# Conditioned linear layer and top-2 mixture-of-experts MLP, both with residuals

A Trainium2 kernel in raw Bass, and a series of changes to it. Each change is traced through the code, then its result is given.

The kernel handles four batches of 512 tokens; each batch runs 24 steps, eight for the shared MLP and sixteen for its two chosen experts. Most operands are split into a float32r high part, by ScalarE, and a low part, by VectorE or GpSimd, and TensorE multiplies the parts. Each step computes gate and up sums in alternating banks of `g_ps` and `u_ps`, forms the hidden tile in place in `u_ps`, and adds the down product into `o_ps` two steps behind. Meanwhile the next batch's first layer is mixed in `l0_ps[:, 0]` and multiplied at step 13. The last three down products go to banks that are free by then, and counting semaphores order engines and DMAs.

## The reference

~~~python
import numpy as np
import jax
import jax.numpy as jnp
def _softmax(x, axis=-1):
    return jax.nn.softmax(x, axis=axis)
def _gelu(x):
    return jax.nn.gelu(x, approximate=True)
def _silu(x):
    return jax.nn.silu(x)
def _sigmoid(x):
    return jax.nn.sigmoid(x)
def _layernorm(x, axis=-1, eps=1e-05):
    m = jnp.mean(x, axis=axis, keepdims=True)
    v = jnp.var(x, axis=axis, keepdims=True)
    return (x - m) / jnp.sqrt(v + eps)
def _scatter_add(tgt, idx, src, axis=0):
    return tgt.at[idx].add(src)
def _segment_sum(src, seg, n):
    return jax.ops.segment_sum(src, seg, n)
kernel_name = 'mk_cond_resid_d2_seqx_r4_bbf4a2'
def setup_inputs(seed: int=0):
    np.random.seed(seed)
    _w = jnp.asarray
    def _rec_inputs():
        import jax
        import jax.numpy as jnp
        _rk = jax.random.key(seed)
        x = 7.22e-05 + 1 * jax.random.normal(jax.random.fold_in(_rk, 1), (4, 512, 256), jnp.float32)
        _lenS = 512 - jax.random.randint(jax.random.fold_in(_rk, 7), (4,), 0, max(1, 512 // 4) + 1, jnp.int32)
        _lenS2 = 512 - jax.random.randint(jax.random.fold_in(_rk, 8), (4,), 0, max(1, 512 // 4) + 1, jnp.int32)
        cond_8 = jax.random.uniform(jax.random.fold_in(_rk, 11), (4, 8), jnp.float32, 0.0, 0.999837)
        return (x, cond_8)
    x, cond_8 = _rec_inputs()
    def _L0_cond_setup():
        import jax, jax.numpy as jnp
        import numpy as np
        key = jax.random.key(seed)
        k1, k2, k3, k4, k5 = jax.random.split(key, 5)
        B, N, T, O, G = (32, 64, 256, 256, 8)
        x = jax.random.normal(k1, (B, N, T), dtype=jnp.float32)
        y = jax.random.uniform(k2, (B, G), dtype=jnp.float32)
        weight = jax.random.normal(k3, (G, O, T), dtype=jnp.float32) * (1.0 / np.sqrt(T))
        mask = jax.random.uniform(k4, (O, T), dtype=jnp.float32)
        bias = jax.random.normal(k5, (O,), dtype=jnp.float32)
        return {'x': x, 'y': y, 'weight': weight, 'mask': mask, 'bias': bias}
    _L0_cond_all = _L0_cond_setup()
    _L0_cond_in = {k: v for k, v in _L0_cond_all.items() if k in ('weight', 'mask', 'bias')}
    del _L0_cond_all
    def _L1_cond_setup():
        import jax, jax.numpy as jnp
        import numpy as np
        TOP_K = 2
        NUM_MOE_LAYERS = 12
        def _gemma_mlp(x, gate_w, up_w, down_w):
            g = jnp.einsum('bsh,hi->bsi', x, gate_w)
            u = jnp.einsum('bsh,hi->bsi', x, up_w)
            return jnp.einsum('bsi,ih->bsh', jax.nn.gelu(g, approximate=True) * u, down_w)
        key = jax.random.key(seed)
        ks = jax.random.split(key, 8)
        B, S, H, I, E = (32, 64, 256, 1024, 8)
        std = 0.02
        return {'x': jax.random.normal(ks[0], (B, S, H), jnp.float32), 'router_logits': jax.random.normal(ks[1], (B, E), jnp.float32), 'skill_gate': jax.random.normal(ks[2], (E, H, I), jnp.float32) * std, 'skill_up': jax.random.normal(ks[3], (E, H, I), jnp.float32) * std, 'skill_down': jax.random.normal(ks[4], (E, I, H), jnp.float32) * std, 'shared_gate': jax.random.normal(ks[5], (H, I), jnp.float32) * std, 'shared_up': jax.random.normal(ks[6], (H, I), jnp.float32) * std, 'shared_down': jax.random.normal(ks[7], (I, H), jnp.float32) * std}
    _L1_cond_all = _L1_cond_setup()
    _L1_cond_in = {k: v for k, v in _L1_cond_all.items() if k in ('skill_gate', 'skill_up', 'skill_down', 'shared_gate', 'shared_up', 'shared_down')}
    del _L1_cond_all
    return {'x': x, 'cond_8': cond_8, 'L0_cond_weight': _L0_cond_in['weight'], 'L0_cond_mask': _L0_cond_in['mask'], 'L0_cond_bias': _L0_cond_in['bias'], 'L1_cond_skill_gate': _L1_cond_in['skill_gate'], 'L1_cond_skill_up': _L1_cond_in['skill_up'], 'L1_cond_skill_down': _L1_cond_in['skill_down'], 'L1_cond_shared_gate': _L1_cond_in['shared_gate'], 'L1_cond_shared_up': _L1_cond_in['shared_up'], 'L1_cond_shared_down': _L1_cond_in['shared_down']}
def reference(x, cond_8, L0_cond_weight, L0_cond_mask, L0_cond_bias, L1_cond_skill_gate, L1_cond_skill_up, L1_cond_skill_down, L1_cond_shared_gate, L1_cond_shared_up, L1_cond_shared_down):
    import jax
    import jax.numpy as jnp
    def _L0_cond_ref(x, y, weight, mask, bias):
        import jax, jax.numpy as jnp
        import numpy as np
        masked_w = weight * mask[None, :, :]
        w_bot = jnp.einsum('bg,got->bot', y, masked_w)
        return jnp.einsum('bnt,bot->bno', x, w_bot) + bias
    def _L1_cond_ref(x, router_logits, skill_gate, skill_up, skill_down, shared_gate, shared_up, shared_down):
        import jax, jax.numpy as jnp
        import numpy as np
        TOP_K = 2
        NUM_MOE_LAYERS = 12
        def _gemma_mlp(x, gate_w, up_w, down_w):
            g = jnp.einsum('bsh,hi->bsi', x, gate_w)
            u = jnp.einsum('bsh,hi->bsi', x, up_w)
            return jnp.einsum('bsi,ih->bsh', jax.nn.gelu(g, approximate=True) * u, down_w)
        B = x.shape[0]
        E = skill_gate.shape[0]
        rw = jax.nn.softmax(router_logits.astype(jnp.float32), axis=-1)
        w, sel = jax.lax.top_k(rw, TOP_K)
        w = w / w.sum(axis=-1, keepdims=True)
        w = w.astype(x.dtype)
        scale = 1.0 / NUM_MOE_LAYERS
        w = scale * w + (1.0 - scale) * jax.lax.stop_gradient(w)
        dense_w = jnp.zeros((B, E), x.dtype).at[jnp.arange(B)[:, None], sel].add(w)
        def step(acc, params):
            g, u, d, we = params
            return (acc + we[:, None, None] * _gemma_mlp(x, g, u, d), None)
        out, _ = jax.lax.scan(step, jnp.zeros_like(x), (skill_gate, skill_up, skill_down, dense_w.T))
        out = out + _gemma_mlp(x, shared_gate, shared_up, shared_down)
        return out
    x = x + _L0_cond_ref(x, cond_8, L0_cond_weight, L0_cond_mask, L0_cond_bias)
    x = x + _L1_cond_ref(x, cond_8, L1_cond_skill_gate, L1_cond_skill_up, L1_cond_skill_down, L1_cond_shared_gate, L1_cond_shared_up, L1_cond_shared_down)
    return x
_drawn_inputs = setup_inputs
def setup_inputs(seed=0):
    import zlib
    import numpy as np
    out = dict(_drawn_inputs(seed))
    spreads = {}
    factors = {}
    for name, (base, spread) in spreads.items():
        noise = np.random.default_rng([zlib.crc32(name.encode()), seed]).standard_normal(out[name].shape)
        drawn = base * np.exp(spread * noise) if base else spread * noise
        out[name] = jnp.asarray(drawn.astype(out[name].dtype))
    for name, factor in factors.items():
        out[name] = (out[name] * factor).astype(out[name].dtype)
    return out
~~~

## The kernel

This version passes the check below.

~~~python
from contextlib import ExitStack
import concourse.bass as bass
from concourse import mybir
P = 128
F32 = mybir.dt.float32
F32R = mybir.dt.float32r
U32 = mybir.dt.uint32
ALU = mybir.AluOpType
ACT = mybir.ActivationFunctionType
AX_X = mybir.AxisListType.X
TOP_K = 2
SCALE = 1.0 / 12
LAG = 2
FINAL = 3
FIRST = 3
RAW_SLOTS = 8
RING = 8
H_SLOTS = LAG + 1
SPLIT_LEAD = 4
WARM_UP = 5
L0_STEP = 13
def build(nc, xT, cond, l0_w, l0_mask, experts, shared, outT):
    B, _, HH, T = xT.shape
    G = l0_w.shape[0]
    E, CHUNKS, _, WC = experts.shape
    D = HH * P
    L0C = HH * D
    GATE, UP, DOWN = 0, D, 2 * D
    STEPS = (1 + TOP_K) * CHUNKS
    ECH = TOP_K * CHUNKS
    OUT_PIECES = [(hh, slice(0, T)) for hh in range(HH - 1)] + [(HH - 1, slice(t, t + T // 2)) for t in (0, T // 2)]
    TOPPED = B
    ROUTED_SHIFTED = TOPPED + 1
    assert RAW_SLOTS == CHUNKS == RING and STEPS % 2 == 0 and STEPS % H_SLOTS == 0 and G == E == 8 and FIRST + SPLIT_LEAD + 1 == CHUNKS
    with ExitStack() as ctx:
        def sb(name, shape, dt=F32):
            return ctx.enter_context(nc.sbuf_tensor(name, shape, dt))
        def psum(name, shape):
            return ctx.enter_context(nc.psum_tensor(name, shape, F32))
        def sem(name):
            return ctx.enter_context(nc.semaphore(name))
        cond_row = sb("cond_row", [1, B * E])
        ones = sb("ones", [1, P])
        cond_all = sb("cond_all", [P, B, E])
        top = sb("top", [P, B, 8])
        top_idx = sb("top_idx", [P, B, 8], U32)
        shifted = sb("shifted", [P, B, 8])
        exps = sb("exps", [P, B, 8])
        exp_sum = sb("exp_sum", [P, B])
        exp_rsum = sb("exp_rsum", [P, B])
        probs = sb("probs", [P, B, 8])
        pair_sum = sb("pair_sum", [P, B])
        pair_rsum = sb("pair_rsum", [P, B])
        pair = sb("pair", [P, B, TOP_K])
        pair_rest = sb("pair_rest", [P, B, TOP_K])
        route_w = sb("route_w", [P, B * TOP_K])
        cond_cur = sb("cond_cur", [P, G])
        route_cur = sb("route_cur", [P, TOP_K])
        ident = sb("ident", [P, P])
        ident_r = sb("ident_r", [P, P], F32R)
        l0_raw = sb("l0_raw", [P, G, L0C])
        mask = sb("mask", [P, HH, D + 1])
        l0_first = sb("l0_first", [P, L0C])
        l0_hi = sb("l0_hi", [P, L0C], F32R)
        l0_lo = sb("l0_lo", [P, L0C], F32R)
        x_in = sb("x_in", [P, HH, T])
        x_hi = sb("x_hi", [P, HH, T], F32R)
        x_lo = sb("x_lo", [P, HH, T], F32R)
        x1 = sb("x1", [P, 2 * HH * T])
        x1_hi = sb("x1_hi", [P, 2 * HH * T], F32R)
        x1_lo = sb("x1_lo", [P, 2 * HH * T], F32R)
        raw = sb("raw", [P, RAW_SLOTS, WC])
        sh_hi = sb("sh_hi", [P, CHUNKS, WC], F32R)
        sh_lo = sb("sh_lo", [P, CHUNKS, WC], F32R)
        ex_hi = sb("ex_hi", [P, RING, WC], F32R)
        ex_lo = sb("ex_lo", [P, RING, WC], F32R)
        gelu = sb("gelu", [P, 2, T])
        h_hi = sb("h_hi", [P, H_SLOTS, T], F32R)
        h_lo = sb("h_lo", [P, H_SLOTS, T], F32R)
        out_sb = sb("out_sb", [P, HH, T])
        diag = out_sb[:].rearrange("p h t -> p (h t)").rearrange("p (g m) -> p g m", m=P)
        zeros = h_hi[:, H_SLOTS - 1]
        g_ps = psum("g_ps", [P, 2, T])
        u_ps = psum("u_ps", [P, 2, T])
        o_ps = psum("o_ps", [P, HH, T])
        l0_ps = psum("l0_ps", [P, HH, T])
        FINAL_PS = [l0_ps[:, 0], l0_ps[:, 1, 0:T // 2], g_ps[:, 0, 0:T // 2]]
        l0_acc = l0_ps[:, 0]
        mix_ps = u_ps[:, 1, 0:D]
        idle_ps = g_ps[:, 1]
        cond_ps = l0_ps[:, 0, 0:B * E]
        zeroed = sem("zeroed")
        ident_done = sem("ident_done")
        ident_r_done = sem("ident_r_done")
        diag_done = sem("diag_done")
        mixed = sem("mixed")
        cond_in = sem("cond_in")
        cond_spread = sem("cond_spread")
        cond_ready = sem("cond_ready")
        ones_done = sem("ones_done")
        l0_in = [sem(f"l0_in{g}") for g in range(G)]
        mask_in = [sem(f"mask_in{oh}") for oh in range(HH)]
        x_loaded = [sem(f"x_loaded{hh}") for hh in range(HH)]
        raw_in = [sem(f"raw_in{i}") for i in range(RAW_SLOTS)]
        routed = sem("routed")
        indexed = sem("indexed")
        weighed = sem("weighed")
        exp_done = sem("exp_done")
        cond_picked = sem("cond_picked")
        route_picked = sem("route_picked")
        combined = sem("combined")
        masked = sem("masked")
        l0_hi_done = sem("l0_hi_done")
        l0_lo_done = sem("l0_lo_done")
        x_hi_done = sem("x_hi_done")
        x_lo_done = sem("x_lo_done")
        l0_done = sem("l0_done")
        x1_done = sem("x1_done")
        x1_hi_done = sem("x1_hi_done")
        x1_lo_done = sem("x1_lo_done")
        w_hi_done = sem("w_hi_done")
        w_lo_done = sem("w_lo_done")
        part_hi_done = sem("part_hi_done")
        part_lo_done = sem("part_lo_done")
        g_done = sem("g_done")
        u_done = sem("u_done")
        gelu_done = sem("gelu_done")
        h_done = sem("h_done")
        h_hi_done = sem("h_hi_done")
        h_lo_done = sem("h_lo_done")
        down_done = sem("down_done")
        sum0_done = sem("sum0_done")
        out_done = sem("out_done")
        last_out_done = sem("last_out_done")
        rest_done = sem("rest_done")
        final_done = sem("final_done")
        stored = sem("stored")
        def bias_of(oh):
            return mask[:, oh, D:D + 1]
        def x1_at(t, b, hh):
            at = (b % 2) * (HH * T) + hh * T
            return t[:, bass.ds(at, T)]
        block = ctx.enter_context(nc.Block())
        @block.sync
        def _(sp):
            def load_x_half(b, hh):
                sp.dma_start(x_in[:, hh], xT[bass.ds(b, 1), :, hh].rearrange("a p t -> (a p) t")).then_inc(x_loaded[hh], 16)
            def load_x(b):
                if isinstance(b, int) and b == 1:
                    sp.wait_ge(x_hi_done, HH)
                    sp.wait_ge(x_lo_done, HH)
                else:
                    sp.wait_ge(x1_done, HH * b)
                for hh in range(HH):
                    load_x_half(b, hh)
            def load_l0(g):
                sp.dma_start(l0_raw[:, g], l0_w[g]).then_inc(l0_in[g], 16)
            def load_expert(b, j, e):
                sp.wait_ge(w_lo_done, ECH * b + CHUNKS + j - RAW_SLOTS + 1)
                src = experts[bass.ds(e, 1), j % CHUNKS].rearrange("a p w -> (a p) w")
                sp.dma_start(raw[:, j % RAW_SLOTS], src).then_inc(raw_in[j % RAW_SLOTS], 16)
            def expert_of(b, k):
                return sp.value_load(top_idx[0:1, bass.ds(b, 1), k], min_val=0, max_val=E - 1)
            def batch(b, with_next):
                if with_next and not isinstance(b, int):
                    load_x(b + 1)
                e = expert_of(b, 1)
                for j in range(CHUNKS, ECH):
                    load_expert(b, j, e)
                if with_next:
                    e = expert_of(b + 1, 0)
                    for j in range(CHUNKS):
                        load_expert(b + 1, j, e)
                for i, (hh, tokens) in enumerate(OUT_PIECES):
                    if with_next:
                        sp.wait_ge(out_done, len(OUT_PIECES) * b + i + 2)
                    elif i != 1:
                        sp.wait_ge(last_out_done, i + 1)
                    if with_next or i != 1:
                        dst = outT[bass.ds(b, 1), :, hh, tokens].rearrange("a p t -> (a p) t")
                        sp.dma_start(dst, out_sb[:, hh, tokens]).then_inc(stored, 16)
            sp.sem_inc(stored, 1)
            for g in range(2):
                load_l0(g)
            load_x_half(0, 0)
            for g in range(2, 4):
                load_l0(g)
            load_x_half(0, 1)
            for g in range(4, G):
                load_l0(g)
            for oh in range(HH):
                sp.dma_start(mask[:, oh], l0_mask[oh]).then_inc(mask_in[oh], 16)
            for c in range(CHUNKS):
                sp.dma_start(raw[:, c % RAW_SLOTS], shared[c]).then_inc(raw_in[c % RAW_SLOTS], 16)
            load_x(1)
            sp.wait_ge(indexed, B)
            e = expert_of(0, 0)
            for j in range(CHUNKS):
                load_expert(0, j, e)
            batch(0, True)
            with sp.Fori(1, B - 1) as b:
                batch(b, True)
            batch(B - 1, False)
            sp.wait_ge(stored, 16 * len(OUT_PIECES) * B + 1)
        @block.tensor
        def _(pe):
            def mix_l0(g):
                pe.wait_ge(diag_done, g + 1)
                pe.wait_ge(l0_in[g], 16)
                mm = pe.matmul(mix_ps, diag[:, g], l0_raw[:, g, D:2 * D], start=(g == 0), stop=(g == G - 1))
                if g == G - 1:
                    mm.then_inc(mixed, 1)
            def pass_x():
                pe.wait_ge(ident_r_done, 1)
                for hh in range(HH):
                    pe.wait_ge(x_hi_done, hh + 1)
                    pe.matmul(l0_ps[:, hh], ident_r[:], x_hi[:, hh], start=True, stop=False)
                    pe.wait_ge(x_lo_done, hh + 1)
                    pe.matmul(l0_ps[:, hh], ident_r[:], x_lo[:, hh], start=False, stop=False)
            def first_layer_0():
                for oh in range(HH):
                    pe.wait_ge(l0_hi_done, oh + 1)
                    for x in (x_hi, x_lo):
                        for th in range(HH):
                            at = oh * D + th * P
                            pe.matmul(l0_ps[:, oh], l0_hi[:, at:at + P], x[:, th], start=False, stop=False)
                    pe.wait_ge(l0_lo_done, oh + 1)
                    for th in range(HH):
                        at = oh * D + th * P
                        mm = pe.matmul(l0_ps[:, oh], l0_lo[:, at:at + P], x_hi[:, th], start=False, stop=(th == HH - 1))
                    mm.then_inc(l0_done, 1)
            def first_layer(b):
                pe.wait_ge(l0_hi_done, HH * b + HH)
                pe.wait_ge(l0_lo_done, HH * b + HH)
                for oh in range(HH):
                    for th in range(HH):
                        for w in (l0_hi, l0_lo):
                            if oh == 0 and w is l0_hi:
                                pe.wait_ge(x_hi_done, HH * b + th + 1)
                            at = oh * D + th * P
                            pe.matmul(l0_ps[:, oh], w[:, at:at + P], x_hi[:, th], start=(th == 0 and w is l0_hi), stop=False)
                pe.wait_ge(x_lo_done, HH * b + HH)
                for oh in range(HH):
                    for th in range(HH):
                        at = oh * D + th * P
                        mm = pe.matmul(l0_ps[:, oh], l0_hi[:, at:at + P], x_lo[:, th], start=False, stop=(th == HH - 1))
                    mm.then_inc(l0_done, 1)
            def weights(s):
                if s < CHUNKS:
                    return sh_hi[:, s], sh_lo[:, s]
                return ex_hi[:, (s - CHUNKS) % RING], ex_lo[:, (s - CHUNKS) % RING]
            def gate_up(b, s):
                n = STEPS * b + s
                w_hi, w_lo = weights(s)
                by_parts = isinstance(b, int) and b == 0 and s < FIRST
                if by_parts:
                    pass
                elif s < CHUNKS:
                    pe.wait_ge(w_lo_done, s + 1)
                else:
                    pe.wait_ge(w_lo_done, ECH * b + s + 1)
                gate, up = (g_ps[:, s % 2], GATE), (u_ps[:, s % 2], UP)
                for hh in range(HH):
                    if s == 0:
                        pe.wait_ge(x1_hi_done, HH * b + hh + 1)
                    for (ps, off), free in ((gate, gelu_done), (up, h_lo_done)):
                        if hh == 0 and (not isinstance(n, int) or n >= 2):
                            pe.wait_ge(free, n - 1)
                        at = off + hh * P
                        for w in (w_hi, w_lo):
                            if by_parts and hh == 0:
                                pe.wait_ge(part_hi_done if w is w_hi else part_lo_done, 2 * s + (off == UP) + 1)
                            pe.matmul(ps, w[:, at:at + P], x1_at(x1_hi, b, hh), start=(hh == 0 and w is w_hi), stop=False)
                for (ps, off), done in ((gate, g_done), (up, u_done)):
                    for hh in range(HH):
                        if s == 0 and off == GATE:
                            pe.wait_ge(x1_lo_done, HH * b + hh + 1)
                        at = off + hh * P
                        mm = pe.matmul(ps, w_hi[:, at:at + P], x1_at(x1_lo, b, hh), start=False, stop=(hh == HH - 1))
                    mm.then_inc(done, 1)
            def down(b, s):
                n = STEPS * b + s
                w_hi, w_lo = weights(s)
                pe.wait_ge(h_lo_done, n + 1)
                if isinstance(b, int) and b == 0 and s < FIRST:
                    pe.wait_ge(w_lo_done, s + 1)
                if s == 0:
                    pe.wait_ge(out_done, len(OUT_PIECES) * b + 1)
                closes = isinstance(b, int) and b == B - 1 and s == STEPS - FINAL - 1
                for oh in range(HH):
                    at = DOWN + oh * P
                    for i, (w, x) in enumerate(((w_hi, h_hi), (w_hi, h_lo), (w_lo, h_hi))):
                        mm = pe.matmul(o_ps[:, oh], w[:, at:at + P], x[:, s % H_SLOTS], start=(s == 0 and i == 0), stop=((closes or s == STEPS - 1) and i == 2))
                    if s == STEPS - 1 and oh == 0:
                        mm.then_inc(sum0_done, 1)
                mm.then_inc(down_done, 1)
            def final_down(s):
                w_hi, w_lo = weights(s)
                pe.wait_ge(h_lo_done, STEPS * (B - 1) + s + 1)
                if s == STEPS - FINAL:
                    pe.wait_ge(gelu_done, STEPS * B - 1)
                for ps, (oh, tokens) in zip(FINAL_PS, OUT_PIECES):
                    at = DOWN + oh * P
                    for i, (w, x) in enumerate(((w_hi, h_hi), (w_hi, h_lo), (w_lo, h_hi))):
                        mm = pe.matmul(ps, w[:, at:at + P], x[:, s % H_SLOTS, tokens], start=(s == STEPS - FINAL and i == 0), stop=(s == STEPS - 1 and i == 2))
                    if s == STEPS - 1:
                        mm.then_inc(final_done, 1)
            def batch(b, with_next):
                for s in range(STEPS):
                    if s + LAG < STEPS:
                        gate_up(b, s + LAG)
                    elif with_next:
                        gate_up(b + 1, s + LAG - STEPS)
                    if with_next or s < STEPS - FINAL:
                        down(b, s)
                    else:
                        final_down(s)
                    if with_next and s == L0_STEP:
                        first_layer(b + 1)
            def keep_warm(count):
                for _ in range(count):
                    pe.matmul(idle_ps, zeros[:, 0:P], zeros, start=True, stop=True)
            def spread_cond():
                pe.wait_ge(ones_done, 1)
                pe.wait_ge(cond_in, 16)
                pe.matmul(cond_ps, ones[:], cond_row[:], start=True, stop=True).then_inc(cond_spread, 1)
            pe.wait_ge(zeroed, 1)
            keep_warm(WARM_UP)
            spread_cond()
            keep_warm(2)
            for g in range(G):
                if g == G - 2:
                    pass_x()
                mix_l0(g)
                if g < G // 2:
                    keep_warm(1)
            first_layer_0()
            for s in range(LAG):
                gate_up(0, s)
            with pe.Fori(0, B - 1) as b:
                batch(b, True)
            batch(B - 1, False)
        @block.scalar
        def _(act):
            def split_x(b, hh):
                act.wait_ge(x_loaded[hh], 16 * b + 16)
                if hh == 0 and not isinstance(b, int):
                    act.wait_ge(l0_done, HH * b)
                act.copy(x_hi[:, hh], x_in[:, hh]).then_inc(x_hi_done, 1)
            def split_l0_0(oh):
                act.wait_ge(masked, oh + 1)
                act.copy(l0_hi[:, oh * D:(oh + 1) * D], l0_first[:, oh * D:(oh + 1) * D]).then_inc(l0_hi_done, 1)
            def split_l0(b):
                act.wait_ge(masked, HH * b + HH)
                act.copy(l0_hi[:], l0_acc).then_inc(l0_hi_done, HH)
            def split_x1(b, hh):
                act.wait_ge(x1_done, HH * b + hh + 1)
                act.copy(x1_at(x1_hi, b, hh), x1_at(x1, b, hh)).then_inc(x1_hi_done, 1)
            def split_shared(c):
                act.wait_ge(raw_in[c], 16)
                act.copy(sh_hi[:, c], raw[:, c]).then_inc(w_hi_done, 1)
            def split_part(c, off):
                act.wait_ge(raw_in[c], 16)
                act.copy(sh_hi[:, c, off:off + D], raw[:, c, off:off + D]).then_inc(w_hi_done if off == DOWN else part_hi_done, 1)
            def scale_ident(g):
                act.activation(diag[:, g], ident[:], ACT.Identity, scale=cond_all[:, 0, g:g + 1]).then_inc(diag_done, 1)
            def first_x1_hi(oh):
                act.wait_ge(l0_done, oh + 1)
                act.activation(x1_at(x1_hi, 0, oh), l0_ps[:, oh], ACT.Identity, bias=bias_of(oh)).then_inc(x1_hi_done, 1)
            def first_x1(oh):
                act.wait_ge(x1_lo_done, oh + 1)
                act.activation(x1_at(x1, 0, oh), l0_ps[:, oh], ACT.Identity, bias=bias_of(oh)).then_inc(x1_done, 1)
            def step(b, s):
                n = STEPS * b + s
                act.wait_ge(g_done, n + 1)
                act.activation(gelu[:, s % 2], g_ps[:, s % 2], ACT.Gelu_apprx_tanh).then_inc(gelu_done, 1)
                j = s - SPLIT_LEAD
                early = isinstance(b, int) and b == 0
                if early and s == 0:
                    split_part(FIRST - 1, DOWN)
                if 0 <= j < ECH:
                    act.wait_ge(raw_in[j % RAW_SLOTS], (CHUNKS // RAW_SLOTS + j // RAW_SLOTS + 1 + (ECH // RAW_SLOTS) * b) * 16)
                    act.wait_ge(down_done, STEPS * b + j + 1)
                    act.copy(ex_hi[:, j % RING], raw[:, j % RAW_SLOTS]).then_inc(w_hi_done, 1)
                act.wait_ge(h_done, n + 1)
                act.copy(h_hi[:, s % H_SLOTS], u_ps[:, s % 2]).then_inc(h_hi_done, 1)
                if early and s < HH:
                    first_x1(s)
                if early and s < SPLIT_LEAD:
                    split_shared(FIRST + s)
                if early and s == SPLIT_LEAD - 1:
                    split_shared(FIRST + SPLIT_LEAD)
            def batch(b, with_next):
                for s in range(STEPS):
                    step(b, s)
                    if with_next:
                        if s in (4, 5):
                            split_x(b + 1, s - 4)
                        if s == L0_STEP - 2:
                            split_l0(b + 1)
                        if s in (L0_STEP + 2, L0_STEP + 3):
                            split_x1(b + 1, s - L0_STEP - 2)
            act.dma_start(cond_row[:], cond).then_inc(cond_in, 16)
            act.wait_ge(ident_done, 2)
            act.copy(ident_r[:], ident[:]).then_inc(ident_r_done, 1)
            act.wait_ge(cond_ready, 1)
            for g in range(2):
                scale_ident(g)
            act.wait_ge(routed, ROUTED_SHIFTED)
            act.activation(exps[:], shifted[:], ACT.Exp).then_inc(exp_done, 1)
            for g in range(2, G):
                scale_ident(g)
            for hh in range(HH):
                split_x(0, hh)
            act.activation(gelu[:, 0, 0:8], shifted[:, 0], ACT.Gelu_apprx_tanh)
            for oh in range(HH):
                split_l0_0(oh)
            split_part(0, GATE)
            split_part(0, UP)
            first_x1_hi(0)
            split_part(1, GATE)
            first_x1_hi(1)
            split_part(1, UP)
            split_part(2, GATE)
            split_part(2, UP)
            for c in range(FIRST - 1):
                split_part(c, DOWN)
            batch(0, True)
            with act.Fori(1, B - 1) as b:
                batch(b, True)
            batch(B - 1, False)
            hh, tokens = OUT_PIECES[1]
            act.wait_ge(last_out_done, 2)
            act.dma_start(outT[B - 1, :, hh, tokens], out_sb[:, hh, tokens]).then_inc(stored, 16)
        @block.vector
        def _(dve):
            def route_top():
                dve.wait_ge(cond_spread, 1)
                dve.tensor_copy(cond_all[:].rearrange("p b e -> p (b e)"), cond_ps).then_inc(cond_ready, 1)
                dve.wait_ge(cond_ready, 1)
                for b in range(B):
                    dve.max(top[:, b], cond_all[:, b]).then_inc(routed, 1)
                dve.wait_ge(routed, TOPPED)
                dve.tensor_tensor(shifted[:], top[:], top[:, :, 0:1].to_broadcast([P, B, 8]), ALU.subtract).then_inc(routed, 1)
            def route_index():
                for b in range(B):
                    dve.max_index(top_idx[:, b], top[:, b], cond_all[:, b]).then_inc(indexed, 1)
            def route_weigh(s):
                if s == 3:
                    dve.wait_ge(exp_done, 1)
                    dve.reduce_sum(exp_sum[:], exps[:], AX_X).then_inc(weighed, 1)
                    dve.wait_ge(weighed, 1)
                    dve.reciprocal(exp_rsum[:], exp_sum[:]).then_inc(weighed, 1)
                if s == 4:
                    dve.wait_ge(weighed, 2)
                    dve.tensor_tensor(probs[:], exps[:], exp_rsum[:].unsqueeze(2).to_broadcast([P, B, 8]), ALU.mult).then_inc(weighed, 1)
                    dve.wait_ge(weighed, 3)
                    dve.tensor_tensor(pair_sum[:], probs[:, :, 0], probs[:, :, 1], ALU.add).then_inc(weighed, 1)
                if s == 5:
                    dve.wait_ge(weighed, 4)
                    dve.reciprocal(pair_rsum[:], pair_sum[:]).then_inc(weighed, 1)
                    dve.wait_ge(weighed, 5)
                    dve.tensor_tensor(pair[:], probs[:, :, 0:TOP_K], pair_rsum[:].unsqueeze(2).to_broadcast([P, B, TOP_K]), ALU.mult).then_inc(weighed, 1)
                if s == 6:
                    dve.wait_ge(weighed, 6)
                    dve.tensor_scalar(pair_rest[:], pair[:], 1.0 - SCALE, None, ALU.mult).then_inc(weighed, 1)
                    dve.wait_ge(weighed, 7)
                    dve.scalar_tensor_tensor(route_w[:].rearrange("p (b k) -> p b k", k=TOP_K), pair[:], SCALE, pair_rest[:],
                                             ALU.mult, ALU.add).then_inc(weighed, 1)
            def pick_cond(b):
                dve.tensor_copy(cond_cur[:], cond_all[:].rearrange("p b e -> p (b e)")[:, bass.ds(b * G, G)]).then_inc(cond_picked, 1)
            def half(t, oh):
                return t[:, oh * D:(oh + 1) * D]
            def combine_0(g):
                dve.wait_ge(l0_in[g], 16)
                acc, w = half(l0_first, 0), l0_raw[:, g, 0:D]
                if g == 0:
                    dve.tensor_scalar(acc, w, cond_all[:, 0, g:g + 1], None, ALU.mult).then_inc(combined, 1)
                else:
                    dve.wait_ge(combined, g)
                    dve.scalar_tensor_tensor(acc, w, cond_all[:, 0, g:g + 1], acc, ALU.mult, ALU.add).then_inc(combined, 1)
            def apply_mask_0(oh):
                dve.wait_ge(mask_in[oh], 16)
                if oh == 0:
                    dve.wait_ge(combined, G)
                    mix = half(l0_first, 0)
                else:
                    dve.wait_ge(mixed, 1)
                    mix = mix_ps
                dve.tensor_tensor(half(l0_first, oh), mix, mask[:, oh, 0:D], ALU.mult).then_inc(masked, 1)
            def split_l0_0(oh):
                dve.wait_ge(l0_hi_done, oh + 1)
                dve.tensor_tensor(half(l0_lo, oh), half(l0_first, oh), half(l0_hi, oh).bitcast(F32), ALU.subtract).then_inc(l0_lo_done, 1)
            def first_x1_lo(oh):
                dve.wait_ge(x1_hi_done, oh + 1)
                dve.scalar_tensor_tensor(x1_at(x1_lo, 0, oh), l0_ps[:, oh], bias_of(oh), x1_at(x1_hi, 0, oh).bitcast(F32), ALU.add, ALU.subtract).then_inc(x1_lo_done, 1)
            def combine(b, g):
                if g == 0:
                    dve.wait_ge(cond_picked, b)
                    dve.wait_ge(x1_done, HH * b)
                    dve.tensor_scalar(l0_acc, l0_raw[:, g], cond_cur[:, g:g + 1], None, ALU.mult).then_inc(combined, 1)
                else:
                    dve.wait_ge(combined, G * b + g)
                    dve.scalar_tensor_tensor(l0_acc, l0_raw[:, g], cond_cur[:, g:g + 1], l0_acc, ALU.mult, ALU.add).then_inc(combined, 1)
            def apply_mask(b):
                dve.wait_ge(combined, G * b + G)
                acc = l0_acc.rearrange("p (o d) -> p o d", o=HH)
                dve.tensor_tensor(acc, acc, mask[:, :, 0:D], ALU.mult).then_inc(masked, HH)
            def split_l0(b):
                dve.wait_ge(l0_hi_done, HH * b + HH)
                dve.tensor_tensor(l0_lo[:], l0_acc, l0_hi[:].bitcast(F32), ALU.subtract).then_inc(l0_lo_done, HH)
            def split_x(b, hh):
                dve.wait_ge(x_hi_done, HH * b + hh + 1)
                dve.tensor_tensor(x_lo[:, hh], x_in[:, hh], x_hi[:, hh].bitcast(F32), ALU.subtract).then_inc(x_lo_done, 1)
            def residual(b, oh):
                dve.wait_ge(l0_done, HH * b + oh + 1)
                dve.scalar_tensor_tensor(x1_at(x1, b, oh), l0_ps[:, oh], bias_of(oh), x_in[:, oh], ALU.add, ALU.add).then_inc(x1_done, 1)
            def split_x1(b, hh):
                dve.wait_ge(x1_hi_done, HH * b + hh + 1)
                dve.tensor_tensor(x1_at(x1_lo, b, hh), x1_at(x1, b, hh), x1_at(x1_hi, b, hh).bitcast(F32), ALU.subtract).then_inc(x1_lo_done, 1)
            def pick_route(b):
                dve.tensor_copy(route_cur[:], route_w[:, bass.ds(b * TOP_K, TOP_K)]).then_inc(route_picked, 1)
            def form_h(b, s):
                n = STEPS * b + s
                dve.wait_ge(gelu_done, n + 1)
                dve.wait_ge(u_done, n + 1)
                if s < CHUNKS:
                    dve.tensor_tensor(u_ps[:, s % 2], gelu[:, s % 2], u_ps[:, s % 2], ALU.mult).then_inc(h_done, 1)
                else:
                    if s == CHUNKS:
                        dve.wait_ge(route_picked, b + 1)
                    k = s // CHUNKS - 1
                    dve.scalar_tensor_tensor(u_ps[:, s % 2], gelu[:, s % 2], route_cur[:, k:k + 1], u_ps[:, s % 2], ALU.mult, ALU.mult).then_inc(h_done, 1)
            def split_h(b, s):
                n = STEPS * b + s
                dve.wait_ge(h_hi_done, n + 1)
                dve.tensor_tensor(h_lo[:, s % H_SLOTS], u_ps[:, s % 2], h_hi[:, s % H_SLOTS].bitcast(F32), ALU.subtract).then_inc(h_lo_done, 1)
            def store_ready(b):
                dve.wait_ge(stored, 16 * len(OUT_PIECES) * b + 1)
                dve.wait_ge(x1_done, HH * (b + 1))
                dve.wait_ge(sum0_done, b + 1)
                for i, (hh, tokens) in enumerate(OUT_PIECES):
                    if i == HH - 1:
                        dve.wait_ge(down_done, STEPS * b + STEPS)
                    x1_piece = x1[:, bass.ds((b % 2) * (HH * T) + hh * T + tokens.start, tokens.stop - tokens.start)]
                    dve.tensor_tensor(out_sb[:, hh, tokens], x1_piece, o_ps[:, hh, tokens], ALU.add).then_inc(out_done, 1)
            def add_rest():
                dve.wait_ge(stored, 16 * len(OUT_PIECES) * (B - 1) + 1)
                dve.wait_ge(x1_done, HH * B)
                dve.wait_ge(down_done, STEPS * B - FINAL)
                at = ((B - 1) % 2) * (HH * T)
                for hh in range(HH):
                    dve.tensor_tensor(out_sb[:, hh], x1[:, at + hh * T:at + (hh + 1) * T], o_ps[:, hh], ALU.add).then_inc(rest_done, 1)
            def add_final():
                for i, (ps, (hh, tokens)) in enumerate(zip(FINAL_PS, OUT_PIECES)):
                    dve.wait_ge(rest_done, hh + 1)
                    dve.wait_ge(final_done, i + 1)
                    dve.tensor_tensor(out_sb[:, hh, tokens], out_sb[:, hh, tokens], ps, ALU.add).then_inc(last_out_done, 1)
            def beside(b, s, with_next):
                if isinstance(b, int) and b == 0:
                    route_weigh(s)
                if s == CHUNKS - 1:
                    if isinstance(b, int) and b == 0:
                        dve.wait_ge(weighed, 8)
                    pick_route(b)
                if with_next:
                    if s == 1:
                        pick_cond(b + 1)
                    if 2 <= s < 2 + G:
                        combine(b + 1, s - 2)
                    if s == L0_STEP - 3:
                        apply_mask(b + 1)
                    if s == L0_STEP - 1:
                        split_l0(b + 1)
                    if s in (L0_STEP - 2, L0_STEP):
                        split_x(b + 1, (s - L0_STEP + 2) // 2)
                    if s in (L0_STEP + 2, L0_STEP + 3):
                        residual(b + 1, s - L0_STEP - 2)
                    if s in (L0_STEP + 4, L0_STEP + 5):
                        split_x1(b + 1, s - L0_STEP - 4)
            def batch(b, with_next):
                for s in range(1, STEPS):
                    if not with_next and s == STEPS - 1:
                        add_rest()
                    form_h(b, s)
                    beside(b, s, with_next)
                    split_h(b, s)
                if with_next:
                    form_h(b + 1, 0)
                    split_h(b + 1, 0)
                    store_ready(b)
                else:
                    add_final()
            dve.sem_inc(out_done, 1)
            route_top()
            for g in range(5):
                combine_0(g)
            split_x(0, 0)
            combine_0(5)
            split_x(0, 1)
            for g in range(6, G):
                combine_0(g)
            for oh in range(HH):
                apply_mask_0(oh)
            for oh in range(HH):
                split_l0_0(oh)
            for oh in range(HH):
                first_x1_lo(oh)
            route_index()
            form_h(0, 0)
            split_h(0, 0)
            batch(0, True)
            with dve.Fori(1, B - 1) as b:
                batch(b, True)
            batch(B - 1, False)
        @block.gpsimd
        def _(pool):
            def split_weights(hi_done, count, slot, hi, lo):
                pool.wait_ge(hi_done, count)
                pool.tensor_tensor(lo, raw[:, slot], hi.bitcast(F32), ALU.subtract).then_inc(w_lo_done, 1)
            def split_part(count, c, off):
                pool.wait_ge(part_hi_done, count)
                pool.tensor_tensor(sh_lo[:, c, off:off + D], raw[:, c, off:off + D], sh_hi[:, c, off:off + D].bitcast(F32), ALU.subtract).then_inc(part_lo_done, 1)
            def split_down(c):
                pool.wait_ge(w_hi_done, c + 1)
                pool.tensor_tensor(sh_lo[:, c, DOWN:DOWN + D], raw[:, c, DOWN:DOWN + D], sh_hi[:, c, DOWN:DOWN + D].bitcast(F32), ALU.subtract).then_inc(w_lo_done, 1)
            pool.memset(zeros.bitcast(U32), 0).then_inc(zeroed, 1)
            pool.memset(ones[:], 1.0).then_inc(ones_done, 1)
            pool.memset(ident[:], 1.0).then_inc(ident_done, 1)
            pool.wait_ge(ident_done, 1)
            pool.affine_select(ident[:], ident[:], [[-1, P]], ALU.is_equal, 0.0, base=0, channel_multiplier=1).then_inc(ident_done, 1)
            for c in range(FIRST):
                for i, off in enumerate((GATE, UP)):
                    split_part(2 * c + i + 1, c, off)
            for c in range(FIRST):
                split_down(c)
            for c in range(FIRST, CHUNKS):
                split_weights(w_hi_done, c + 1, c, sh_hi[:, c], sh_lo[:, c])
            with pool.Fori(0, B) as b:
                for j in range(ECH):
                    split_weights(w_hi_done, ECH * b + CHUNKS + j + 1, j % RAW_SLOTS, ex_hi[:, j % RING], ex_lo[:, j % RING])
def kernel(**inputs):
    import numpy as np
    import concourse.bacc as bacc
    from concourse.bass_utils import run_bass_kernel_spmd
    def pack(gate, up, down):
        E, H, I = gate.shape
        rows = lambda a: a.reshape(E, H // P, P, I // P, P).transpose(0, 3, 2, 1, 4).reshape(E, I // P, P, H)
        return np.concatenate([rows(gate), rows(up), down.reshape(E, I // P, P, H)], axis=-1)
    def by_halves(w):
        w = w.reshape(*w.shape[:-2], HH, P, HH, P)
        return np.moveaxis(w, (-1, -4, -2, -3), (-4, -3, -2, -1)).reshape(*w.shape[:-4], P, HH * D)
    a = {k: np.asarray(v) for k, v in inputs.items()}
    B, T, D = a["x"].shape
    G = a["L0_cond_weight"].shape[0]
    HH = D // P
    arrays = {
        "xT": a["x"].transpose(0, 2, 1).reshape(B, HH, P, T).transpose(0, 2, 1, 3),
        "cond": a["cond_8"].reshape(1, -1),
        "l0_w": by_halves(a["L0_cond_weight"]),
        "l0_mask": np.concatenate([by_halves(a["L0_cond_mask"]).reshape(P, HH, D).transpose(1, 0, 2),
                                   a["L0_cond_bias"].reshape(HH, P, 1)], axis=-1),
        "experts": pack(a["L1_cond_skill_gate"], a["L1_cond_skill_up"], a["L1_cond_skill_down"]),
        "shared": pack(a["L1_cond_shared_gate"][None], a["L1_cond_shared_up"][None], a["L1_cond_shared_down"][None])[0],
    }
    arrays = {k: np.ascontiguousarray(v) for k, v in arrays.items()}
    nc = bacc.Bacc("TRN2", target_bir_lowering=False, num_devices=1)
    args = [nc.dram_tensor(k, v.shape, mybir.dt.from_np(v.dtype), kind="ExternalInput").ap() for k, v in arrays.items()]
    outT = nc.dram_tensor("outT", (B, P, HH, T), F32, kind="ExternalOutput").ap()
    build(nc, *args, outT)
    r = run_bass_kernel_spmd(nc, [arrays], core_ids=[0])
    out = r.results[0]["outT"]
    return np.ascontiguousarray(out.transpose(0, 3, 2, 1).reshape(B, T, D))
~~~

## The check

Each version is built for the chip and then run in the instruction-level simulator with its race detector on. The run must end, and the outputs must be finite and agree with the reference within bounds. A version can fail by a data race (a PSUM bank conflict among them), a semaphore race, a deadlock, NaN or inf, wrong values, a read of memory that it has not written, or a refusal by the build. The simulator fills memory that was never written with NaN and refuses most reads of bytes that still belong to an earlier tile.

## Change 1, to the kernel above

~~~diff
--- before.py
+++ after.py
@@ -230,11 +230,12 @@
                         mm = pe.matmul(l0_ps[:, oh], l0_lo[:, at:at + P], x_hi[:, th], start=False, stop=(th == HH - 1))
                     mm.then_inc(l0_done, 1)
             def first_layer(b):
-                pe.wait_ge(l0_hi_done, HH * b + HH)
-                pe.wait_ge(l0_lo_done, HH * b + HH)
+                pe.wait_ge(x1_done, HH * b)
                 for oh in range(HH):
                     for th in range(HH):
-                        for w in (l0_hi, l0_lo):
+                        for w, w_done in ((l0_hi, l0_hi_done), (l0_lo, l0_lo_done)):
+                            if th == 0:
+                                pe.wait_ge(w_done, HH * b + oh + 1)
                             if oh == 0 and w is l0_hi:
                                 pe.wait_ge(x_hi_done, HH * b + th + 1)
                             at = oh * D + th * P
@@ -282,8 +283,6 @@
                 n = STEPS * b + s
                 w_hi, w_lo = weights(s)
                 pe.wait_ge(h_lo_done, n + 1)
-                if isinstance(b, int) and b == 0 and s < FIRST:
-                    pe.wait_ge(w_lo_done, s + 1)
                 if s == 0:
                     pe.wait_ge(out_done, len(OUT_PIECES) * b + 1)
                 closes = isinstance(b, int) and b == B - 1 and s == STEPS - FINAL - 1
@@ -329,11 +328,9 @@
             spread_cond()
             keep_warm(2)
             for g in range(G):
-                if g == G - 2:
-                    pass_x()
                 mix_l0(g)
-                if g < G // 2:
-                    keep_warm(1)
+                keep_warm(1)
+            pass_x()
             first_layer_0()
             for s in range(LAG):
                 gate_up(0, s)
~~~

The change makes `first_layer` wait on `x1_done` and per-half `l0_hi_done`/`l0_lo_done` counts, drops `down`'s `w_lo_done` wait, and moves `pass_x` after all `mix_l0` calls, with more `keep_warm`. Two things are to be checked: whether `split_l0` has finished reading `l0_acc` before `first_layer` first writes `l0_ps[:, 0]`, and whether `split_down` has written chunk `s` of `sh_lo` before `down` reads it.

`split_l0(b + 1)` runs in `beside` at step 12 and reads `l0_acc`, the bank `l0_ps[:, 0]`. The first matmul into that bank now waits for `l0_hi_done`, which ScalarE raises, so that count says nothing of VectorE's read. `first_layer(b + 1)` is issued after `down(b, 13)`, whose `pe.wait_ge(h_lo_done, n + 1)` asks for 24b + 14, the increment of `split_h(b, 13)`. That instruction stands behind `split_l0` in a queue that the Trainium skill, "PSUM — Partial Sum Buffer", calls strict FIFO. The read is over before the write.

The removed wait in `down` needs an integer `b` of 0, but `down` gets the register of `pe.Fori(0, B - 1)` or `B - 1`, so it was never emitted. `gate_up(b, 2)` precedes `down(b, 0)` and waits for `w_lo_done` 3, which covers `split_down` 0 to 2. For steps 3 to 7, `gate_up(b, s)` waits for `s + 1` before `down(b, s)`.

`mix_l0`, `keep_warm` and `pass_x` write `u_ps[:, 1]`, `g_ps[:, 1]` and `l0_ps`, separate banks, and `pass_x` still opens the sums that `first_layer_0` continues.

Verdict: it passes the check.

Result: the version passed the check.

## Change 2, to the kernel above

~~~diff
--- before.py
+++ after.py
@@ -12,7 +12,7 @@
 SCALE = 1.0 / 12
 LAG = 2
 FINAL = 3
-FIRST = 3
+FIRST = 2
 RAW_SLOTS = 8
 RING = 8
 H_SLOTS = LAG + 1
@@ -31,7 +31,7 @@
     OUT_PIECES = [(hh, slice(0, T)) for hh in range(HH - 1)] + [(HH - 1, slice(t, t + T // 2)) for t in (0, T // 2)]
     TOPPED = B
     ROUTED_SHIFTED = TOPPED + 1
-    assert RAW_SLOTS == CHUNKS == RING and STEPS % 2 == 0 and STEPS % H_SLOTS == 0 and G == E == 8 and FIRST + SPLIT_LEAD + 1 == CHUNKS
+    assert RAW_SLOTS == CHUNKS == RING and STEPS % 2 == 0 and STEPS % H_SLOTS == 0 and G == E == 8
     with ExitStack() as ctx:
         def sb(name, shape, dt=F32):
             return ctx.enter_context(nc.sbuf_tensor(name, shape, dt))
~~~

The change sets `FIRST` to 2 and drops from the assert the clause that ties `FIRST`, `SPLIT_LEAD` and `CHUNKS` together. Two things are to be checked: whether the `split_part` calls for chunk 2, written with a literal index, agree with `part_hi_done` and the later `split_shared(2)`, and whether `step`'s `split_shared` calls write every `sh_hi` chunk from `FIRST` to `CHUNKS - 1`.

ScalarE's six literal `split_part` calls bring `part_hi_done` to 6. Pool's `for c in range(FIRST)` loop now waits for 1 to 4, and `gate_up(0, 0)` and `gate_up(0, 1)` also stop at 4. The two calls for chunk 2 write bytes that `split_shared(2)` writes again from the same `raw[:, 2]`, and Pool's split of chunk 2 waits for `w_hi_done` 3, which that second write raises. The extra calls are harmless.

In `step`, `s < SPLIT_LEAD` gives `split_shared` 2, 3, 4 and 5, and `s == SPLIT_LEAD - 1` gives 2 + 4 = 6. The calls therefore end one short of `CHUNKS - 1`. `w_hi_done` reaches 2 by the `DOWN` parts of chunks 0 and 1, and 7 by chunks 2 to 6.

Pool's loop to `CHUNKS` still issues `split_weights` for chunk 7, waiting for 8. Step 4 supplies the eighth increment with its copy into `ex_hi[:, 0]`. Pool then reads `sh_hi[:, 7]`, which holds nothing. The short count would also stall Pool at 24 with `gate_up(0, 23)` waiting on it, but that lies later in Pool's queue.

Verdict: it reads memory that it has not written, or goes out of bounds.

Result: the version read memory that it had not written, or went out of bounds.

~~~text
RuntimeError: Attempt to read data for sbuf tensor sh_hi (id: 37) accessed memory that's uninitialized
~~~

## Change 3, to the kernel above

~~~diff
--- before.py
+++ after.py
@@ -29,6 +29,7 @@
     STEPS = (1 + TOP_K) * CHUNKS
     ECH = TOP_K * CHUNKS
     OUT_PIECES = [(hh, slice(0, T)) for hh in range(HH - 1)] + [(HH - 1, slice(t, t + T // 2)) for t in (0, T // 2)]
+    LAST_PIECES = [(hh, slice(t, t + T // 2)) for hh, t in ((0, 0), (1, 0), (1, T // 2), (0, T // 2))]
     TOPPED = B
     ROUTED_SHIFTED = TOPPED + 1
     assert RAW_SLOTS == CHUNKS == RING and STEPS % 2 == 0 and STEPS % H_SLOTS == 0 and G == E == 8 and FIRST + SPLIT_LEAD + 1 == CHUNKS
@@ -84,7 +85,7 @@
         u_ps = psum("u_ps", [P, 2, T])
         o_ps = psum("o_ps", [P, HH, T])
         l0_ps = psum("l0_ps", [P, HH, T])
-        FINAL_PS = [l0_ps[:, 0], l0_ps[:, 1, 0:T // 2], g_ps[:, 0, 0:T // 2]]
+        FINAL_PS = [l0_ps[:, 0, 0:T // 2], l0_ps[:, 1, 0:T // 2], g_ps[:, 0, 0:T // 2], u_ps[:, 0, 0:T // 2]]
         l0_acc = l0_ps[:, 0]
         mix_ps = u_ps[:, 1, 0:D]
         idle_ps = g_ps[:, 1]
@@ -171,14 +172,16 @@
                     e = expert_of(b + 1, 0)
                     for j in range(CHUNKS):
                         load_expert(b + 1, j, e)
-                for i, (hh, tokens) in enumerate(OUT_PIECES):
-                    if with_next:
+                if with_next:
+                    for i, (hh, tokens) in enumerate(OUT_PIECES):
                         sp.wait_ge(out_done, len(OUT_PIECES) * b + i + 2)
-                    elif i != 1:
-                        sp.wait_ge(last_out_done, i + 1)
-                    if with_next or i != 1:
                         dst = outT[bass.ds(b, 1), :, hh, tokens].rearrange("a p t -> (a p) t")
                         sp.dma_start(dst, out_sb[:, hh, tokens]).then_inc(stored, 16)
+                else:
+                    for i, (hh, tokens) in enumerate(LAST_PIECES):
+                        if i % 2 == 0:
+                            sp.wait_ge(last_out_done, i + 1)
+                            sp.dma_start(outT[B - 1, :, hh, tokens], out_sb[:, hh, tokens]).then_inc(stored, 16)
             sp.sem_inc(stored, 1)
             for g in range(2):
                 load_l0(g)
@@ -201,7 +204,7 @@
             with sp.Fori(1, B - 1) as b:
                 batch(b, True)
             batch(B - 1, False)
-            sp.wait_ge(stored, 16 * len(OUT_PIECES) * B + 1)
+            sp.wait_ge(stored, 16 * (len(OUT_PIECES) * (B - 1) + len(LAST_PIECES)) + 1)
         @block.tensor
         def _(pe):
             def mix_l0(g):
@@ -297,9 +300,11 @@
             def final_down(s):
                 w_hi, w_lo = weights(s)
                 pe.wait_ge(h_lo_done, STEPS * (B - 1) + s + 1)
-                if s == STEPS - FINAL:
-                    pe.wait_ge(gelu_done, STEPS * B - 1)
-                for ps, (oh, tokens) in zip(FINAL_PS, OUT_PIECES):
+                for n, (ps, (oh, tokens)) in enumerate(zip(FINAL_PS, LAST_PIECES)):
+                    if s == STEPS - FINAL and n == 2:
+                        pe.wait_ge(gelu_done, STEPS * B - 1)
+                    if s == STEPS - FINAL and n == 3:
+                        pe.wait_ge(h_lo_done, STEPS * B - 1)
                     at = DOWN + oh * P
                     for i, (w, x) in enumerate(((w_hi, h_hi), (w_hi, h_lo), (w_lo, h_hi))):
                         mm = pe.matmul(ps, w[:, at:at + P], x[:, s % H_SLOTS, tokens], start=(s == STEPS - FINAL and i == 0), stop=(s == STEPS - 1 and i == 2))
@@ -429,9 +434,10 @@
             with act.Fori(1, B - 1) as b:
                 batch(b, True)
             batch(B - 1, False)
-            hh, tokens = OUT_PIECES[1]
-            act.wait_ge(last_out_done, 2)
-            act.dma_start(outT[B - 1, :, hh, tokens], out_sb[:, hh, tokens]).then_inc(stored, 16)
+            for i, (hh, tokens) in enumerate(LAST_PIECES):
+                if i % 2 == 1:
+                    act.wait_ge(last_out_done, i + 1)
+                    act.dma_start(outT[B - 1, :, hh, tokens], out_sb[:, hh, tokens]).then_inc(stored, 16)
         @block.vector
         def _(dve):
             def route_top():
@@ -552,7 +558,7 @@
                 for hh in range(HH):
                     dve.tensor_tensor(out_sb[:, hh], x1[:, at + hh * T:at + (hh + 1) * T], o_ps[:, hh], ALU.add).then_inc(rest_done, 1)
             def add_final():
-                for i, (ps, (hh, tokens)) in enumerate(zip(FINAL_PS, OUT_PIECES)):
+                for i, (ps, (hh, tokens)) in enumerate(zip(FINAL_PS, LAST_PIECES)):
                     dve.wait_ge(rest_done, hh + 1)
                     dve.wait_ge(final_done, i + 1)
                     dve.tensor_tensor(out_sb[:, hh, tokens], out_sb[:, hh, tokens], ps, ALU.add).then_inc(last_out_done, 1)
@@ -593,12 +599,12 @@
                     add_final()
             dve.sem_inc(out_done, 1)
             route_top()
-            for g in range(5):
+            for g in range(4):
                 combine_0(g)
             split_x(0, 0)
-            combine_0(5)
+            combine_0(4)
             split_x(0, 1)
-            for g in range(6, G):
+            for g in range(5, G):
                 combine_0(g)
             for oh in range(HH):
                 apply_mask_0(oh)
~~~

The change splits the last batch's output into four half-row `LAST_PIECES`, the fourth summed in `u_ps[:, 0]`, shares their stores between two queues, and moves `split_x` earlier among the `combine_0` calls. Two things are to be checked: whether the `h_lo_done` wait at `n == 3` is reachable and follows the last other use of `u_ps[:, 0]`, and whether each piece is stored once, after its `add_final` sum.

In `final_down(21)` the wait at `n == 3` asks for `h_lo_done` 24 * 4 - 1 = 95, the increment of `split_h(3, 22)`. Step 22 is the last even step, so that instruction is the last reader of `u_ps[:, 0]` before the new sum, and it waited for ScalarE's `h_hi` copy. Its inputs come from `gate_up(3, 22)`, issued at step 20, and VectorE runs it before `add_rest`, so nothing behind the wait is needed to reach it. The wait for `gelu_done` 95 likewise frees `g_ps[:, 0]` at `n == 2`. The four sums open in four different banks, so no `start` clears another sum.

`final_down(23)` raises `final_done` once per piece, and `add_final` waits for `i + 1` before raising `last_out_done`. The sync queue stores pieces 0 and 2 after counts 1 and 3, ScalarE's queue pieces 1 and 3 after 2 and 4. The pieces cover both halves of both rows, and the closing wait is 16 * (9 + 4) + 1 = 209, all increments of `stored`.

The `combine_0` calls still run 0 to 7 once each, and `split_x` waits on ScalarE copies that need no `combine_0`.

Verdict: it passes the check.

Result: the version passed the check.
